# A change to a kernel

A Trainium2 kernel in Tile for eight cores. Each change is traced through the code before it is run; then its result is given, and at the end why.

## The inputs

From the reference program:

~~~python
kernel_name = 'mk_decoder_preln_d1_seqx_r4_de38f0'
~~~

The reference program's inputs, by name, type and shape, before any split over the cores:

~~~text
x: bfloat16 [2, 1024, 256]
ctx_768: bfloat16 [2, 64, 192]
L0_attn_Wq: bfloat16 [256, 256]
L0_attn_Wk: bfloat16 [256, 256]
L0_attn_Wv: bfloat16 [256, 256]
L0_attn_Wo: bfloat16 [256, 256]
L0_attn_W_down_kv: bfloat16 [256, 64]
L0_attn_W_up_k: bfloat16 [64, 256]
L0_attn_W_up_v: bfloat16 [64, 256]
L0_xattn_q_w: bfloat16 [256, 256]
L0_xattn_q_b: bfloat16 [256]
L0_xattn_kv_w: bfloat16 [192, 512]
L0_xattn_kv_b: bfloat16 [512]
L0_xattn_proj_w: bfloat16 [256, 256]
L0_xattn_proj_b: bfloat16 [256]
L0_ffn_Wr: bfloat16 [256, 16]
L0_ffn_Wg: bfloat16 [16, 256, 128]
L0_ffn_Wu: bfloat16 [16, 256, 128]
L0_ffn_Wd: bfloat16 [16, 128, 256]
L0_ffn_Sg: bfloat16 [256, 256]
L0_ffn_Su: bfloat16 [256, 256]
L0_ffn_Sd: bfloat16 [256, 256]
~~~

## The kernel

This version passes the check below.

~~~python
import ml_dtypes
import numpy as np
import concourse.bass as bass
from concourse import mybir
from concourse.libnrt import PhysicalAddress, get_dma_mask_from_physical, logical_to_physical_core_id
ACT = mybir.ActivationFunctionType
ALU = mybir.AluOpType
AX = mybir.AxisListType
F32 = mybir.dt.float32
BF = mybir.dt.bfloat16
F16 = mybir.dt.float16
U32 = mybir.dt.uint32
RATE = 0.01 * 0.01
SHIFT = 30.0
EPS = 1e-5
def input_shard_spec():
    return {"x": ("core_a", None, None), "ctx_768": ("core_a", None, None)}
def _tables():
    j = np.arange(1024, dtype=np.float64)
    f = np.zeros((4, 128, 1160), np.float64)
    for r in range(4):
        up = (j + 256 * r < 1024).astype(np.float64)
        up[:256] = 1.0
        plus = up * np.exp(-RATE * j)
        minus = (1 - up) * np.exp(RATE * (j - 1024))
        cols = np.r_[0:256, 392:1160]
        f[r, :64, cols] = plus[:, None]
        f[r, 64:, cols] = minus[:, None]
        f[r, 64:, 256:384] = np.exp(RATE * j[:128])
        f[r, :, 384:392] = (1.0 / (plus + minus)).reshape(8, 128).T
    i = np.arange(256, dtype=np.float64)
    sg = np.exp(RATE * np.stack([i, -i])) / 16.0
    g = np.repeat(sg, 64, axis=0)
    k = np.arange(128)
    small = np.zeros((128, 154))
    small[:, 0:128] = np.minimum(1.0, np.exp(2 * RATE * (k[:, None] - k[None, :])))
    small[k, 128 + k // 16] = 1
    small[k, 136 + k // 64] = 1
    small[:, 138:154] = np.arange(16)
    sel = np.zeros((128, 8, 2, 64))
    for h in range(16):
        sel[h, h // 2, h % 2, :] = -1
    f32 = lambda a, *s: np.ascontiguousarray(a.reshape(*s), dtype=np.float32)
    return (
        f32(f, 512, 1160),
        f32(g, 128, 256),
        f32(small, 128, 154),
        np.ascontiguousarray(sel.reshape(128, 1024)).astype(ml_dtypes.bfloat16),
        np.eye(128, dtype=np.float16),
        np.eye(128).astype(ml_dtypes.bfloat16),
    )
def kernel(tc, ins, outs):
    nc = tc.nc
    out = outs[0]
    V, S, G, T, SP = nc.vector, nc.scalar, nc.gpsimd, nc.tensor, nc.sync
    ftab, gtab, stab, selt, idt, idbt = [
        nc.inline_tensor(a, name=f"tab{n}") for n, a in enumerate(_tables())
    ]
    from contextlib import ExitStack
    with ExitStack() as es:
        cp = es.enter_context(tc.tile_pool(name="const", bufs=1))
        wp = es.enter_context(tc.tile_pool(name="work", bufs=2))
        fp = es.enter_context(tc.tile_pool(name="ffn", bufs=3))
        pp_ = es.enter_context(tc.tile_pool(name="probs", bufs=10))
        ps_o = es.enter_context(tc.tile_pool(name="ps_o", bufs=1, space=bass.MemoryType.PSUM))
        ps_m = es.enter_context(tc.tile_pool(name="ps_m", bufs=2, space=bass.MemoryType.PSUM))
        es_s = es.enter_context(ExitStack())
        ps_s = es_s.enter_context(tc.tile_pool(name="ps_s", bufs=2, space=bass.MemoryType.PSUM))
        def ctile(shape, dt, name):
            return cp.tile(shape, dt, name=name, tag=name)
        def mps(shape, dt=F32):
            return ps_m.tile(shape, dt, name="mps", tag="mps")
        x = ins["x"]
        pid = SP.partition_id()
        r4 = SP.snap(pid % 4)
        xr = [ctile([128, 2, 256], BF, f"xr{p}") for p in range(4)]
        def load_x(p):
            SP.dma_start(
                out=xr[p][:],
                in_=x[0, bass.ds(((r4 + p) % 4) * 256, 256), :].rearrange("(t p) d -> p t d", p=128),
            )
        def load(eng, shape, src, name, dt=BF):
            t = ctile(shape, dt, name)
            eng.dma_start(out=t[:], in_=src)
            return t
        wupk = ctile([128, 256], BF, "wupk")
        wupv = ctile([128, 256], BF, "wupv")
        fac = ctile([128, 1160], F32, "fac")
        mhalf = ctile([128, 2], F32, "mhalf")
        V.memset(mhalf[:], -0.5)
        ident = load(S, [128, 128], idt[:, :], "ident", F16)
        wk = load(S, [128, 2, 256], ins["L0_attn_Wk"].rearrange("(p j) n -> p j n", j=2), "wk")
        wv = load(S, [128, 2, 256], ins["L0_attn_Wv"].rearrange("(p j) n -> p j n", j=2), "wv")
        load_x(0)
        wd_ = load(G, [128, 2, 64], ins["L0_attn_W_down_kv"].rearrange("(m p) c -> p m c", p=128), "wdn")
        gt = load(G, [128, 256], gtab[:, :], "gt", F32)
        S.dma_start(out=wupk[0:64, :], in_=ins["L0_attn_W_up_k"][:, :])
        wq = load(SP, [128, 2, 256], ins["L0_attn_Wq"].rearrange("(p j) n -> p j n", j=2), "wq")
        small = load(S, [128, 154], stab[:, :], "small", F32)
        wact = ctile([128, 2], F32, "wact")
        S.activation(out=wact[:], in_=mhalf[:], func=ACT.Exp)
        mt, mk, mv_, iota = small[:, 0:128], small[:, 128:136], small[:, 136:138], small[:, 138:154]
        load_x(1)
        load_x(2)
        SP.dma_start(out=fac[:, 0:392], in_=ftab[bass.ds(r4 * 128, 128), 0:392])
        load_x(3)
        SP.dma_start(out=fac[:, 392:1160], in_=ftab[bass.ds(r4 * 128, 128), 392:1160])
        SP.dma_start(out=wupv[0:64, :], in_=ins["L0_attn_W_up_v"][:, :])
        SP.dma_start(out=wupv[64:128, :], in_=ins["L0_attn_W_up_v"][:, :])
        identb = load(SP, [128, 128], idbt[:, :], "identb", BF)
        ctx = load(SP, [64, 192], ins["ctx_768"][0], "ctx")
        kvw = ctile([128, 2, 512], BF, "kvw")
        SP.dma_start(out=kvw[:, 0, :], in_=ins["L0_xattn_kv_w"][0:128, :])
        SP.dma_start(out=kvw[0:64, 1, :], in_=ins["L0_xattn_kv_w"][128:192, :])
        brow = ctile([128, 4, 256], BF, "brow")
        wo = load(SP, [128, 2, 256], ins["L0_attn_Wo"].rearrange("(c p) n -> p c n", p=128), "wo")
        qw = load(SP, [128, 2, 256], ins["L0_xattn_q_w"].rearrange("(p j) n -> p j n", j=2), "qw")
        pw = load(SP, [128, 2, 256], ins["L0_xattn_proj_w"].rearrange("(c p) n -> p c n", p=128), "pw")
        sel = load(SP, [128, 8, 128], selt.rearrange("p (a b) -> p a b", a=8), "sel", BF)
        wr = load(SP, [128, 2, 16], ins["L0_ffn_Wr"].rearrange("(p j) e -> p j e", j=2), "wr")
        sgw = load(SP, [128, 2, 256], ins["L0_ffn_Sg"].rearrange("(p j) n -> p j n", j=2), "sgw")
        suw = load(SP, [128, 2, 256], ins["L0_ffn_Su"].rearrange("(p j) n -> p j n", j=2), "suw")
        sdw = load(SP, [128, 2, 256], ins["L0_ffn_Sd"].rearrange("(c p) n -> p c n", p=128), "sdw")
        wg, wu, wd = [], [], []
        for q in range(4):
            es4 = slice(4 * q, 4 * q + 4)
            wg.append(load(SP, [128, 4, 2, 128], ins["L0_ffn_Wg"][es4].rearrange("e (p j) n -> p e j n", j=2), f"wg{q}"))
            wu.append(load(SP, [128, 4, 2, 128], ins["L0_ffn_Wu"][es4].rearrange("e (p j) n -> p e j n", j=2), f"wu{q}"))
            wd.append(load(SP, [128, 4, 256], ins["L0_ffn_Wd"][es4].rearrange("e f n -> f e n"), f"wd{q}"))
        PEN = mybir.EngineType
        warm = ctile([128, 2], F32, "warm")
        V.memset(warm[:], 1.0)
        G.tensor_tensor(out=warm[:], in0=warm[:], in1=mhalf[:], op=ALU.pow)
        V.memset(wupk[64:128, :], 0.0)
        zer = ctile([128, 512], F16, "zer")
        V.memset(zer[:], 0.0)
        vaug = ctile([128, 8, 16, 17], F16, "vaug")
        V.memset(vaug[:, :, :, 16:17], 1.0)
        def ln_stats(srcs, name):
            n = len(srcs)
            fin = ln_front(srcs, name)
            return fin()
        def ln_front(srcs, name):
            n = len(srcs)
            st = wp.tile([128, n, 6], F32, name="st" + name, tag="st" + name)
            mv = wp.tile([128, n, 2], F32, name="mvv" + name, tag="mvv" + name)
            ve = wp.tile([128, n], F32, name="ve" + name, tag="ve" + name)
            rs = wp.tile([128, n], F32, name="rs" + name, tag="rs" + name)
            for i in range(n):
                V.bn_stats(out=st[:, i], in_=srcs[i])
            for i in range(n):
                V.bn_aggr(out=mv[:, i], in_=st[:, i])
            V.tensor_scalar(out=ve[:], in0=mv[:, :, 1], scalar1=EPS, scalar2=None, op0=ALU.add)
            def fin():
                G.tensor_tensor(out=rs[:], in0=ve[:], in1=mhalf[:, 0:n], op=ALU.pow)
                return [(mv[:, i, 0:1], rs[:, i : i + 1]) for i in range(n)]
            return fin
        def ln_apply(src, mean, rs, name, eng=V):
            xh = wp.tile([128, 256], F16, name="xh" + name, tag="xh" + name)
            eng.tensor_scalar(out=xh[:], in0=src, scalar1=mean, scalar2=rs, op0=ALU.subtract, op1=ALU.mult)
            return xh
        def ln_nb(mean, rs, name):
            nb = wp.tile([128, 1], F32, name="nb" + name, tag="nb" + name)
            V.tensor_scalar(out=nb[:], in0=mean, scalar1=rs, scalar2=-1.0, op0=ALU.mult, op1=ALU.mult)
            return nb
        def ln_apply_act(src, rs, nb, name):
            xh = wp.tile([128, 256], F16, name="xh" + name, tag="xh" + name)
            S.activation(out=xh[:], in_=src, func=ACT.Identity, bias=nb[:], scale=rs)
            return xh
        def ln_T(tp, xh):
            for j in range(2):
                T.transpose(tp[:, j, :], xh[:].rearrange("p (d j) -> p j d", j=2)[:, j, :], ident[:])
        def layernorm_T(src):
            ((mean, rs),) = ln_stats([src], "c")
            xh = ln_apply(src, mean, rs, "c")
            yield
            tp = mps([128, 2, 128], F16)
            ln_T(tp, xh)
            return tp
        xT = [ctile([128, 2, 256], F16, f"xT{p}") for p in range(4)]
        lat = [ctile([128, 256], F16, f"lat{p}") for p in range(4)]
        latb = ctile([128, 128], F16, "latb")
        qT = [ctile([128, 2, 128], F16, f"qT{t}") for t in range(2)]
        qa = [ctile([128, 16, 128], F16, f"qa{t}") for t in range(2)]
        bd = ctile([128, 2, 8, 2, 64], F16, "bd")
        wkvT = ctile([128, 2, 2, 128], F16, "wkvT")
        wkd = ctile([128, 2, 2, 64], F16, "wkd")
        def q_proj(t):
            qp = mps([128, 2, 128])
            for c in range(2):
                for j in range(2):
                    T.matmul(qp[:, c, :], wq[:, j, c * 128 : (c + 1) * 128], xT[0][:, j, t * 128 : (t + 1) * 128], start=(j == 0), stop=(j == 1))
            (V.tensor_copy if t else S.copy)(out=qT[t][:], in_=qp[:])
        def q_absorb(t, g):
            if t == 0 and g < 2:
                qp = ps_o.tile([128, 4, 128], F32, name=f"qp{g}", tag=f"o{g}")
            else:
                qp = mps([128, 4, 128])
            c = g // 2
            for hh in range(4):
                T.matmul(qp[:, hh, :], bd[:, c, 4 * (g % 2) + hh].rearrange("p a c -> p (a c)"), qT[t][:, c, :])
            V.tensor_tensor(out=qa[t][:, 4 * g : 4 * g + 4, :], in0=qp[:], in1=gt[:, t * 128 : (t + 1) * 128].unsqueeze(1).to_broadcast([128, 4, 128]), op=ALU.mult)
        def fcol(p):
            return 0 if p == 0 else 392 + (p - 1) * 256
        def lat_mm(p, cols, dup=False):
            lo, hi = cols
            lp = mps([128, hi - lo])
            for j in range(2):
                T.matmul(lp[:], wkd[:, j].rearrange("p a c -> p (a c)"), xT[p][:, j, lo:hi], start=(j == 0), stop=(j == 1))
            V.tensor_tensor(out=lat[p][:, lo:hi], in0=lp[:], in1=fac[:, fcol(p) + lo : fcol(p) + hi], op=ALU.mult)
            if dup:
                V.tensor_tensor(out=latb[:], in0=lp[:], in1=fac[:, 256:384], op=ALU.mult)
        def v_up(p):
            vp = mps([128, 2, 256])
            for t in range(2):
                T.matmul(vp[:, t, :], lat[p][:, t * 128 : t * 128 + 128], wupv[:])
            V.tensor_tensor(out=vaug[:, 2 * p : 2 * p + 2, :, 0:16], in0=vp[:].rearrange("p t (h d) -> p t h d", d=16), in1=fac[:, 384 + 2 * p : 386 + 2 * p].unsqueeze(2).unsqueeze(3).to_broadcast([128, 2, 16, 16]), op=ALU.mult)
        def dummy(n, rhs=None):
            rhs = zer[:] if rhs is None else rhs
            wt = ps_o.tile([128, 512], F32, name="wt", tag="o1")
            for _ in range(n):
                T.matmul(wt[:, 0 : rhs.shape[-1]], zer[:, 0:128], rhs)
        def prologue():
            dummy(5)
            tp = ps_s.tile([128, 2, 512], F32, name="s", tag="s")[:, 0].rearrange("p (m j d) -> p m j d", m=2, j=2)
            for m in range(2):
                for j in range(2):
                    T.matmul(tp[:, m, j, :], wk[:, j, m * 128 : (m + 1) * 128], ident[:], start=True, stop=False)
                    T.matmul(tp[:, m, j, :], wv[:, j, m * 128 : (m + 1) * 128], ident[:], start=False, stop=True)
            S.copy(out=wkvT[:], in_=tp)
            upT = mps([128, 2, 64])
            for c in range(2):
                T.matmul(upT[:, c, :], wupk[:, c * 128 : (c + 1) * 128], ident[:, 0:64])
            def mkbd(c):
                V.tensor_tensor(out=bd[:, c, :, 0, :], in0=upT[:, c, :].unsqueeze(1).to_broadcast([128, 8, 64]), in1=mk.unsqueeze(2).to_broadcast([128, 8, 64]), op=ALU.mult)
            def dupbd(c):
                V.tensor_copy(out=bd[:, c, :, 1, :], in_=bd[:, c, :, 0, :])
            dummy(1)
            wps = ps_s.tile([128, 2, 512], F32, name="s", tag="s")[:, 0, 0:128].rearrange("p (j c) -> p j c", j=2)
            for j in range(2):
                for m in range(2):
                    T.matmul(wps[:, j, :], wkvT[:, m, j, :], wd_[:, m, :], start=(m == 0), stop=(m == 1))
            S.copy(out=wkd[:], in_=wps.unsqueeze(2).to_broadcast([128, 2, 2, 64]))
            (s0,) = ln_stats([xr[0][:, 0, :]], "a0")
            (s1,) = ln_stats([xr[0][:, 1, :]], "a1")
            mkbd(0)
            xh0 = ln_apply(xr[0][:, 0, :], *s0, "a0")
            tp0 = mps([128, 2, 128], F16)
            ln_T(tp0, xh0)
            S.copy(out=xT[0][:, :, 0:128], in_=tp0[:])
            xh1 = ln_apply(xr[0][:, 1, :], *s1, "a1")
            tp1 = mps([128, 2, 128], F16)
            ln_T(tp1, xh1)
            dummy(2, xh1[:])
            dupbd(0)
            fin1 = ln_front([xr[1][:, 0, :], xr[1][:, 1, :]], "b1")
            b0, b1 = fin1()
            V.tensor_copy(out=xT[0][:, :, 128:256], in_=tp1[:])
            q_proj(0)
            mkbd(1)
            nbs = [ln_nb(*b, f"b1{i}") for i, b in enumerate((b0, b1))]
            xb = [ln_apply_act(xr[1][:, i, :], b[1], nbs[i], f"b1{i}") for i, b in enumerate((b0, b1))]
            q_absorb(0, 0)
            lat_mm(0, (128, 256))
            q_absorb(0, 1)
            tr(1, xb)
            dupbd(1)
        sts, xhs = {}, {}
        def st(p):
            sts[p] = ln_stats([xr[p][:, 0, :], xr[p][:, 1, :]], f"b{p}")
        def xh(p):
            xhs[p] = [ln_apply(xr[p][:, i, :], *sts[p][i], f"b{p}{i}", G if p == 3 else V) for i in range(2)]
        def tr(p, xhs):
            tp = mps([128, 2, 256], F16)
            for i in range(2):
                ln_T(tp[:, :, i * 128 : (i + 1) * 128], xhs[i])
            V.tensor_copy(out=xT[p][:], in_=tp[:])
        o_ps = {}
        def open_o(t):
            o = ps_o.tile([128, 16, 17], F32, name=f"o{t}", tag=f"o{t}")
            T.matmul(o[:].rearrange("p h d -> p (h d)"), zer[:, 0:128], zer[:, 0:272], start=True, stop=False, skip_group_check=True)
            o_ps[t] = o
        sd = [ctile([128, 16, 128], F32, f"sd{t}") for t in range(2)]
        def keys(t, kt):
            return latb[:] if (t == 1 and kt == 0) else lat[kt // 2][:, (kt % 2) * 128 : (kt % 2) * 128 + 128]
        def diag(t, g):
            ds = mps([128, 4, 128]) if t == 0 else ps_o.tile([128, 4, 128], F32, name="ds", tag="o0")
            T.matmul(ds[:].rearrange("p h q -> p (h q)"), keys(t, t), qa[t][:, 4 * g : 4 * g + 4, :].rearrange("p h q -> p (h q)"))
            V.tensor_tensor(out=sd[t][:, 4 * g : 4 * g + 4, :], in0=ds[:], in1=mt.unsqueeze(1).to_broadcast([128, 4, 128]), op=ALU.mult)
        def attn_p(t, kt, half):
            if kt == t:
                src = sd[t][:, 8 * half : 8 * half + 8, :].rearrange("p h q -> p (h q)")
            else:
                s = ps_s.tile([128, 2, 512], F32, name="s", tag="s")
                for gi in range(2):
                    g = 2 * half + gi
                    T.matmul(s[:, gi, :], keys(t, kt), qa[t][:, 4 * g : 4 * g + 4, :].rearrange("p h q -> p (h q)"))
                src = s[:].rearrange("p a n -> p (a n)")
            pr = pp_.tile([128, 8, 128], BF, name="pr", tag="pr")
            S.activation(out=pr[:].rearrange("p h q -> p (h q)"), in_=src, func=ACT.Exp, bias=-SHIFT)
            return pr
        def attn_o(t, kt, half, pr, last):
            for hh in range(8):
                h = half * 8 + hh
                T.matmul(o_ps[t][:, h, :], pr[:, hh, :], vaug[:, kt, h, :], start=False, stop=last, skip_group_check=True)
        def attn(t, kt, last):
            for half in range(2):
                attn_o(t, kt, half, attn_p(t, kt, half), last)
        def normalise(o, t, name):
            rl = wp.tile([128, 16], F32, name="rl", tag="rl")
            V.reciprocal(out=rl[:], in_=o[:, :, 16])
            on = wp.tile([128, 256], F16, name="on", tag="on")
            V.tensor_tensor(out=on[:].rearrange("p (h d) -> p h d", d=16), in0=o[:, :, 0:16], in1=rl[:].unsqueeze(2).to_broadcast([128, 16, 16]), op=ALU.mult)
            yield
            tp = mps([128, 2, 128], F16)
            for c in range(2):
                T.transpose(tp[:, c, :], on[:, c * 128 : (c + 1) * 128], ident[:])
            oT = wp.tile([128, 2, 128], F16, name="oT", tag="oT")
            V.tensor_copy(out=oT[:], in_=tp[:])
            yield
            return oT
        kbd = ctile([128, 2, 512], F16, "kbd")
        vbd = ctile([128, 8, 34], F16, "vbd")
        brow_ld = [(0, ins["L0_xattn_q_b"][:].unsqueeze(0)), (1, ins["L0_xattn_kv_b"][0:256].unsqueeze(0)), (2, ins["L0_xattn_kv_b"][256:512].unsqueeze(0)), (3, ins["L0_xattn_proj_b"][:].unsqueeze(0))]
        mpad = [ctile([128, 128], BF, f"mpad{t}") for t in range(2)]
        ones = ctile([128, 128], F16, "ones")
        cT = ctile([128, 2, 2, 64], BF, "cT")
        def more_consts():
            G.memset(kvw[64:128, 1, :], 0.0)
            G.memset(brow[:], 0.0)
            for i, src in brow_ld:
                SP.dma_start(out=brow[0:1, i, :], in_=src)
            G.memset(ones[:], 1.0)
            G.memset(cT[:], 0.0)
            for t in range(2):
                G.memset(mpad[t][:], 0.0)
        def cross_prep():
            ctp = mps([128, 2, 64], BF)
            T.transpose(ctp[:, 0, :], ctx[:, 0:128], identb[0:64, 0:64])
            T.transpose(ctp[0:64, 1, :], ctx[:, 128:192], identb[0:64, 0:64])
            V.tensor_copy(out=cT[:, 0, :, :], in_=ctp[:, 0, :].unsqueeze(1).to_broadcast([128, 2, 64]))
            V.tensor_copy(out=cT[0:64, 1, :, :], in_=ctp[0:64, 1, :].unsqueeze(1).to_broadcast([64, 2, 64]))
            yield
            for gg in range(2):
                kp = mps([128, 64])
                for c in range(2):
                    T.matmul(kp[:], kvw[:, c, gg * 128 : (gg + 1) * 128], cT[:, c, 0, :], start=(c == 0), stop=False)
                T.matmul(kp[:], brow[:, 1, gg * 128 : (gg + 1) * 128], ones[:, 0:64], start=False, stop=True)
                V.tensor_tensor(out=kbd[:, gg].rearrange("p (h k) -> p h k", k=64), in0=kp[:].unsqueeze(1).to_broadcast([128, 8, 64]), in1=mk.unsqueeze(2).to_broadcast([128, 8, 64]), op=ALU.mult)
            yield
            vp = mps([128, 256])
            for c in range(2):
                T.matmul(vp[:], cT[:, c].rearrange("p a k -> p (a k)"), kvw[:, c, 256:512], start=(c == 0), stop=False)
            T.matmul(vp[:], ones[:], brow[:, 2, :], start=False, stop=True)
            v5 = vbd[:].rearrange("p a (b d) -> p a b d", d=17)
            for b in range(2):
                V.tensor_scalar(out=v5[:, :, b, 0:16], in0=vp[:].rearrange("p (a b d) -> p a b d", b=2, d=16)[:, :, b, :], scalar1=mv_[:, b : b + 1], scalar2=None, op0=ALU.mult)
                V.tensor_copy(out=v5[:, :, b, 16:17], in_=mv_[:, b : b + 1].unsqueeze(1).to_broadcast([128, 8, 1]))
        x2 = [ctile([128, 256], F32, f"x2_{t}") for t in range(2)]
        xT3 = [ctile([128, 2, 128], F16, f"xT3_{t}") for t in range(2)]
        cw = [ctile([128, 16], F16, f"cw{t}") for t in range(2)]
        def chain(t):
            oT = yield from normalise(o_ps[t], t, "a")
            ap = mps([128, 256])
            for c in range(2):
                T.matmul(ap[:], oT[:, c, :], wo[:, c, :], start=(c == 0), stop=(c == 1))
            x1 = wp.tile([128, 256], F32, name="x1", tag="x1")
            V.tensor_tensor(out=x1[:], in0=ap[:], in1=xr[0][:, t, :], op=ALU.add)
            tp = yield from layernorm_T(x1[:])
            x2T = wp.tile([128, 2, 128], F16, name="x2T", tag="x2T")
            V.tensor_copy(out=x2T[:], in_=tp[:])
            yield
            qp = mps([128, 2, 128])
            for gg in range(2):
                for j in range(2):
                    T.matmul(qp[:, gg, :], qw[:, j, gg * 128 : (gg + 1) * 128], x2T[:, j, :], start=(j == 0), stop=False)
                T.matmul(qp[:, gg, :], brow[:, 0, gg * 128 : (gg + 1) * 128], ones[:], start=False, stop=True)
            q2 = wp.tile([128, 2, 128], F16, name="q2", tag="q2")
            V.tensor_scalar(out=q2[:], in0=qp[:], scalar1=0.25, scalar2=None, op0=ALU.mult)
            yield
            for gg in range(2):
                sn = mps([128, 8, 64])
                T.matmul(sn[:].rearrange("p h k -> p (h k)"), q2[:, gg, :], kbd[:, gg, :])
                V.tensor_reduce(out=mpad[t][:, gg * 8 : gg * 8 + 8], in_=sn[:], axis=AX.X, op=ALU.max)
            yield
            mtp = mps([128, 128], BF)
            T.transpose(mtp[:], mpad[t][:], identb[:])
            mT = wp.tile([128, 128], BF, name="mT", tag="mT")
            V.tensor_copy(out=mT[:], in_=mtp[:])
            yield
            p2 = wp.tile([128, 8, 128], BF, name="p2", tag="p2")
            for gg in range(2):
                st = mps([128, 4, 128])
                for a in range(4):
                    T.matmul(st[:, a, :], kbd[:, gg, a * 128 : (a + 1) * 128], q2[:, gg, :], start=True, stop=False)
                    T.matmul(st[:, a, :], sel[:, gg * 4 + a, :], mT[:], start=False, stop=True)
                S.activation(out=p2[:, gg * 4 : gg * 4 + 4, :], in_=st[:], func=ACT.Exp)
                yield
            o2 = mps([128, 16, 17])
            for a in range(8):
                T.matmul(o2[:, 2 * a : 2 * a + 2, :].rearrange("p h d -> p (h d)"), p2[:, a, :], vbd[:, a, :])
            oT2 = yield from normalise(o2, t, "b")
            pp = mps([128, 256])
            for c in range(2):
                T.matmul(pp[:], oT2[:, c, :], pw[:, c, :], start=(c == 0), stop=False)
            T.matmul(pp[:], ones[:], brow[:, 3, :], start=False, stop=True)
            V.tensor_tensor(out=x2[t][:], in0=pp[:], in1=x1[:], op=ALU.add)
            yield
            tp = yield from layernorm_T(x2[t][:])
            V.tensor_copy(out=xT3[t][:], in_=tp[:])
            yield
            rp = mps([128, 16])
            for j in range(2):
                T.matmul(rp[:], xT3[t][:, j, :], wr[:, j, :], start=(j == 0), stop=(j == 1))
            lg = wp.tile([128, 16], F32, name="lg", tag="lg")
            V.tensor_copy(out=lg[:], in_=rp[:])
            m8 = wp.tile([128, 8], F32, name="m8", tag="m8")
            V.max(out=m8[:], in_=lg[:])
            i8 = wp.tile([128, 8], U32, name="i8", tag="i8")
            V.max_index(out=i8[:], in_max=m8[:], in_values=lg[:])
            i8f = wp.tile([128, 2], F32, name="i8f", tag="i8f")
            V.tensor_copy(out=i8f[:], in_=i8[:, 0:2])
            nm = wp.tile([128, 1], F32, name="nm", tag="nm")
            V.tensor_scalar(out=nm[:], in0=m8[:, 0:1], scalar1=-1.0, scalar2=None, op0=ALU.mult)
            ex = wp.tile([128, 16], F32, name="ex", tag="ex")
            sm = wp.tile([128, 1], F32, name="sm", tag="sm")
            S.activation(out=ex[:], in_=lg[:], func=ACT.Exp, bias=nm[:], accum_out=sm[:])
            rsm = wp.tile([128, 1], F32, name="rsm", tag="rsm")
            V.reciprocal(out=rsm[:], in_=sm[:])
            s0 = wp.tile([128, 16], F32, name="s0", tag="s0")
            V.tensor_scalar(out=s0[:], in0=iota, scalar1=i8f[:, 0:1], scalar2=None, op0=ALU.is_equal)
            s1 = wp.tile([128, 16], F32, name="s1", tag="s1")
            V.scalar_tensor_tensor(out=s1[:], in0=iota, scalar=i8f[:, 1:2], in1=s0[:], op0=ALU.is_equal, op1=ALU.add)
            V.scalar_tensor_tensor(out=cw[t][:], in0=ex[:], scalar=rsm[:], in1=s1[:], op0=ALU.mult, op1=ALU.mult)
            yield
        ot = [ctile([128, 256], BF, f"ot{t}") for t in range(2)]
        cbs = [ctile([128, 16, 128], F16, f"cbs{t}") for t in range(2)]
        def cbcast(t, ps_g):
            for grp in range(4):
                cb = ps_g.tile([128, 4, 128], F32, name="gu", tag="gu")
                for e in range(4):
                    T.matmul(cb[:, e, :], cw[t][:, grp * 4 + e : grp * 4 + e + 1].to_broadcast([128, 128]), ident[:])
                (V.tensor_copy if t and grp % 2 else S.copy)(out=cbs[t][:, 4 * grp : 4 * grp + 4, :], in_=cb[:])
                yield
        def ffn(t, ps_g):
            y = ps_o.tile([128, 256], F32, name=f"y{t}", tag=f"o{t}")
            units = [(grp * 4, 4) for grp in range(4)] + [(None, 2)]
            pend = []
            nu = 0
            def down():
                nonlocal nu
                e0, n, h2 = pend.pop(0)
                for e in range(n):
                    rhs = sdw[:, e, :] if e0 is None else wd[e0 // 4][:, e, :]
                    T.matmul(y[:], h2[:, e, :], rhs, start=(nu == 0), stop=(nu == 17))
                    nu += 1
            for e0, n in units:
                def proj(wa, sa):
                    dst = ps_g.tile([128, n, 128], F32, name="gu", tag="gu")
                    for e in range(n):
                        for j in range(2):
                            lhs = sa[:, j, e * 128 : (e + 1) * 128] if e0 is None else wa[e0 // 4][:, e, j, :]
                            T.matmul(dst[:, e, :], lhs, xT3[t][:, j, :], start=(j == 0), stop=(j == 1))
                    return dst
                def ft(name, dt=BF):
                    return fp.tile([128, n, 128], dt, name=f"{name}{t}", tag=f"{name}{t}")
                gp = proj(wg, sgw)
                th, h1, us, h2 = ft("th", F16), ft("h1"), ft("us"), ft("h2")
                S.activation(out=th[:], in_=gp[:], func=ACT.Tanh, scale=0.5)
                V.scalar_tensor_tensor(out=h1[:], in0=th[:], scalar=1.0, in1=gp[:], op0=ALU.add, op1=ALU.mult)
                yield
                up = proj(wu, suw)
                S.activation(out=us[:], in_=up[:], func=ACT.Copy, scale=0.5)
                if e0 is not None:
                    uc = ft("uc")
                    if t:
                        V.tensor_tensor(out=uc[:], in0=us[:], in1=cbs[t][:, e0 : e0 + n, :], op=ALU.mult)
                    else:
                        for i in (0, 2):
                            G.tensor_tensor(out=uc[:, i : i + 2], in0=us[:, i : i + 2], in1=cbs[t][:, e0 + i : e0 + i + 2, :], op=ALU.mult)
                    us = uc
                V.tensor_tensor(out=h2[:], in0=h1[:], in1=us[:], op=ALU.mult)
                yield
                pend.append((e0, n, h2))
                if len(pend) > 2:
                    down()
                    yield
            while pend:
                down()
            V.tensor_tensor(out=ot[t][:], in0=y[:], in1=x2[t][:], op=ALU.add)
        every = [ctile([128, 8, 256], BF, f"every{t}") for t in range(2)]
        ov = out.rearrange("b (r t p) d -> p t (b r) d", t=2, p=128)
        def send(cc, t):
            S.dma_start(out=ov[:, t, 0, :], in_=ot[t][:])
            recv = cc.sems[t]
            for arm in tc.SwitchCoreId([mybir.EngineType.Pool, mybir.EngineType.SP], n=512):
                me = arm.logical % 8
                if me == 0:
                    cc.wait_entry_barrier(synchronizes=[every[t][:]])
                    inc = 0
                    for r in range(1, 8):
                        ph = logical_to_physical_core_id(arm.logical + r, arm.node_id_4, trn_type="TRN2")
                        inc += bin(get_dma_mask_from_physical(ph, int(arm) % 128)).count("1")
                    cc.wait_inc(recv, inc, acquire=[every[t][:]])
                    SP.dma_start(out=ov[:, t, 1:8, :], in_=every[t][:, 1:8, :])
                else:
                    ph = logical_to_physical_core_id(arm.logical - me, arm.node_id_4, trn_type="TRN2")
                    pa = PhysicalAddress.from_phys(ph, node_id=arm.node_id_4)
                    cc.remote_dma(
                        every[t][:, me, :], ot[t][:], remote_sem=recv, pid=pa.pnc, routing_id=pa.rid,
                        dma_engine_mask=get_dma_mask_from_physical(int(arm) % 128, ph),
                    )
        with tc.collective(replica_groups=[list(range(8))], shared_outs=[e[:] for e in every], sems=2) as cc:
            def run(*gens):
                gens = list(gens)
                while gens:
                    for g in list(gens):
                        if next(g, g) is g:
                            gens.remove(g)
            a_steps = [(1, 0), (2, 0), (3, 0), (1, 1), (2, 1), (3, 1), (4, 0), (5, 0), (4, 1), (5, 1), (6, 0), (0, 0), (7, 0), (6, 1), (0, 1), (7, 1)]
            b_steps = [(0, 0), (2, 0), (3, 0), (4, 0), (5, 0), (6, 0), (0, 1), (2, 1), (3, 1), (4, 1), (5, 1), (6, 1), (7, 0), (7, 1), (1, 0), (1, 1)]
            L = lambda f, *a, **k: (lambda: f(*a, **k))
            hooks = {
                0: [L(lat_mm, 1, (0, 256)), L(q_absorb, 0, 2), L(st, 2)],
                1: [L(open_o, 0), L(q_absorb, 0, 3), L(st, 3), L(xh, 2)],
                2: [lambda: tr(2, xhs[2]), L(lat_mm, 0, (0, 128), dup=True), L(xh, 3)],
                3: [L(lat_mm, 2, (0, 256)), L(v_up, 0)],
                4: [L(v_up, 1), L(q_proj, 1), more_consts],
                5: [L(q_absorb, 1, 0), L(v_up, 2)],
                6: [lambda: tr(3, xhs[3]), L(q_absorb, 1, 1), L(open_o, 1)],
                7: [L(lat_mm, 3, (0, 256)), L(diag, 0, 0)],
                8: [L(v_up, 3), L(diag, 0, 1)],
                9: [L(diag, 0, 2)],
                10: [L(diag, 0, 3)],
                11: [L(q_absorb, 1, 2)],
                12: [L(q_absorb, 1, 3)],
            }
            pend = []
            left = {0: 16, 1: 16}
            def flush():
                t, kt, h, pr = pend.pop(0)
                left[t] -= 1
                attn_o(t, kt, h, pr, left[t] < 2)
            with tc.manual_schedule(engines={PEN.DVE, PEN.Activation, PEN.Pool}):
                prologue()
                for i, (kt, h) in enumerate(a_steps):
                    pend.append((0, kt, h, attn_p(0, kt, h)))
                    for f in hooks.get(i, []):
                        f()
                    if len(pend) > 4:
                        flush()
                while pend:
                    flush()
            run(cross_prep())
            run(chain(0))
            for i, (kt, h) in enumerate(b_steps):
                pend.append((1, kt, h, attn_p(1, kt, h)))
                if 9 <= i < 13:
                    diag(1, i - 9)
                if len(pend) > 2:
                    flush()
            while pend:
                flush()
            es_s.close()
            ps_g = es.enter_context(tc.tile_pool(name="ps_g", bufs=4, space=bass.MemoryType.PSUM))
            run(chain(1))
            run(cbcast(0, ps_g))
            run(ffn(0, ps_g))
            run(cbcast(1, ps_g))
            run(ffn(1, ps_g))
            send(cc, 0)
            send(cc, 1)
~~~

## The check

Each version is built for the chip and then run in the instruction-level simulator with its race detector on. The run must end, and the outputs must be finite and agree with the reference within bounds. A version can fail by a data race, a semaphore race, a deadlock, NaN or inf, wrong values, a read of memory that it has not written, or a refusal by the build. The simulator fills memory that was never written with NaN and refuses most reads of bytes that still belong to an earlier tile. Tile gives a tile its slot at its first write; tiles of one tag take their slots in the order in which the code first writes them, while other ready work may be reordered; a deadlock over slots is found when the kernel is built.

## Change 1, to the kernel above

~~~diff
--- before.py
+++ after.py
@@ -217,7 +217,7 @@
             V.tensor_tensor(out=vaug[:, 2 * p : 2 * p + 2, :, 0:16], in0=vp[:].rearrange("p t (h d) -> p t h d", d=16), in1=fac[:, 384 + 2 * p : 386 + 2 * p].unsqueeze(2).unsqueeze(3).to_broadcast([128, 2, 16, 16]), op=ALU.mult)
         def dummy(n, rhs=None):
             rhs = zer[:] if rhs is None else rhs
-            wt = ps_o.tile([128, 512], F32, name="wt", tag="o1")
+            wt = ps_o.tile([128, 512], F32, name="wt", tag="o1") if rhs is zer or not keep else mps([128, 512])
             for _ in range(n):
                 T.matmul(wt[:, 0 : rhs.shape[-1]], zer[:, 0:128], rhs)
         def prologue():
@@ -400,6 +400,8 @@
             for a in range(8):
                 T.matmul(o2[:, 2 * a : 2 * a + 2, :].rearrange("p h d -> p (h d)"), p2[:, a, :], vbd[:, a, :])
             oT2 = yield from normalise(o2, t, "b")
+            if t:
+                keep.append(oT2)
             pp = mps([128, 256])
             for c in range(2):
                 T.matmul(pp[:], oT2[:, c, :], pw[:, c, :], start=(c == 0), stop=False)
@@ -409,6 +411,8 @@
             tp = yield from layernorm_T(x2[t][:])
             V.tensor_copy(out=xT3[t][:], in_=tp[:])
             yield
+        keep = []
+        def router(t):
             rp = mps([128, 16])
             for j in range(2):
                 T.matmul(rp[:], xT3[t][:, j, :], wr[:, j, :], start=(j == 0), stop=(j == 1))
@@ -432,12 +436,11 @@
             s1 = wp.tile([128, 16], F32, name="s1", tag="s1")
             V.scalar_tensor_tensor(out=s1[:], in0=iota, scalar=i8f[:, 1:2], in1=s0[:], op0=ALU.is_equal, op1=ALU.add)
             V.scalar_tensor_tensor(out=cw[t][:], in0=ex[:], scalar=rsm[:], in1=s1[:], op0=ALU.mult, op1=ALU.mult)
-            yield
         ot = [ctile([128, 256], BF, f"ot{t}") for t in range(2)]
         cbs = [ctile([128, 16, 128], F16, f"cbs{t}") for t in range(2)]
         def cbcast(t, ps_g):
             for grp in range(4):
-                cb = ps_g.tile([128, 4, 128], F32, name="gu", tag="gu")
+                cb = mps([128, 4, 128]) if t else ps_g.tile([128, 4, 128], F32, name="gu", tag="gu")
                 for e in range(4):
                     T.matmul(cb[:, e, :], cw[t][:, grp * 4 + e : grp * 4 + e + 1].to_broadcast([128, 128]), ident[:])
                 (V.tensor_copy if t and grp % 2 else S.copy)(out=cbs[t][:, 4 * grp : 4 * grp + 4, :], in_=cb[:])
@@ -564,9 +567,15 @@
             es_s.close()
             ps_g = es.enter_context(tc.tile_pool(name="ps_g", bufs=4, space=bass.MemoryType.PSUM))
             run(chain(1))
+            router(0)
             run(cbcast(0, ps_g))
             run(ffn(0, ps_g))
+            dummy(5, keep[0][:].rearrange("p c q -> p (c q)"))
+            router(1)
+            f1 = ffn(1, ps_g)
+            next(f1)
+            next(f1)
             run(cbcast(1, ps_g))
-            run(ffn(1, ps_g))
+            run(f1)
             send(cc, 0)
             send(cc, 1)
~~~

### Trace

1. The diff, hunk by hunk.
   - `dummy`: the target `wt` becomes `ps_o` tag `o1` or a `mps` tile, chosen by `rhs is zer or not keep`.
   - `chain`: for t=1, `oT2` (pool `work`, tag `oT`, bufs 2) is appended to `keep`.
   - `chain`/`router`: the tail of `chain` (`rp` through `cw[t]`) becomes a plain function `router(t)`; `keep = []` is defined in front of it.
   - The last `yield` of the old tail is dropped.
   - `cbcast`: `cb` for t=1 comes from `mps` (tag `mps`, 2 banks) in place of `gu` (4 banks).
   - The tail of the kernel: `router(0)` before `cbcast(0)`; after `ffn(0)` come five dummy matmuls on `keep[0]`, `router(1)`, two `next(f1)`, `cbcast(1)`, `run(f1)`.

2. `dummy` in the prologue: is `keep` bound, and which branch is taken? `keep = []` runs in the kernel's body before the `with tc.collective` block calls `prologue()`, so the closure resolves. In the call `dummy(5)`, `rhs` is `zer[:]`, an access pattern and not the object `zer`, so `rhs is zer` is false; `not keep` is true because the list is empty. The tile is therefore the old `o1` tile for `dummy(5)`, `dummy(1)` and `dummy(2, xh1[:])`. Nothing changes there.

3. The late dummy: `dummy(5, keep[0][:].rearrange("p c q -> p (c q)"))`. `keep` holds one element, since `if t:` is true only in `chain(1)`. The rhs is [128, 256] F16 in SBUF, the stationary operand is `zer[:, 0:128]` in F16, and the output is `wt[:, 0:256]` in F32, 1024 bytes inside one 2 KiB bank. These are legal for TensorE. Are the bytes of `oT2` still its own? Tiles of tag `oT` are written four times: chain(0) "a", chain(0) "b", chain(1) "a", chain(1) "b". With bufs 2 the fourth is the last, so no later tile takes its slot, and a release depends on all accessors, this read included. Its writer is `V.tensor_copy(out=oT[:], in_=tp[:])` in `normalise`, earlier in the code. The result is never read, and the `mps` slot is released after the fifth matmul.

4. `router`: do its names exist outside `chain`? It uses `xT3`, `wr`, `iota`, `cw`, `mps`, `wp`, all of the kernel's scope; `s0`, `s1`, `ex`, `sm` are its own locals. `chain` no longer refers to any of them. `chain` still has `yield`s, so `run` still accepts it; `router` has none and is called directly, so it executes at once. `xT3[0]` is a `const` tile with its own tag, written in chain(0) by `V.tensor_copy(out=xT3[t][:], in_=tp[:])`, and remains for `router(0)`. `xT3[1]` likewise comes from chain(1) before `router(1)`. Each `work` tag in the router gets two tiles in all with bufs 2. `cw[0]` is written before `cbcast(0)` reads it, and `cw[1]` before `cbcast(1)` does.

5. `cbcast(1)` on `mps`: `[128, 4, 128]` F32 is 512 × 4 = 2048 bytes, exactly one bank. Four trips use two slots alternately, each with the reader `V.tensor_copy` or `S.copy` following in the same trip. Both VectorE and ScalarE may read PSUM, per the Trainium skill's PSUM page. Could a slot cycle arise with `router(1)` or the dummy? Their `mps` tiles, `wt` and `rp`, have their last accesses earlier in the code, `rp` being read by `V.tensor_copy(out=lg[:], in_=rp[:])`. Those accesses need nothing from `cbcast(1)`. No cycle.

6. The split of `ffn(1)`. `f1 = ffn(1, ps_g)` runs nothing. The first `next(f1)` creates `y` (tag `o1`, not yet written), enters `units[0] = (0, 4)`, and does `gp = proj(wg, sgw)`, the `ft` tiles, the Tanh and `h1`, and stops at the first `yield`. These read `xT3[1]` and `wg[0]`, both written. Nothing of `cbs` is touched yet.

7. The second `next(f1)` resumes after that yield: `up = proj(wu, suw)`, then `S.activation(out=us[:], in_=up[:], func=ACT.Copy, scale=0.5)`. Where does it stop? The next `yield` stands after `V.tensor_tensor(out=h2[:], in0=h1[:], in1=us[:], op=ALU.mult)`. Between them is `if e0 is not None:`, and e0 = 0 is not None. With t = 1 the branch taken is `V.tensor_tensor(out=uc[:], in0=us[:], in1=cbs[t][:, e0 : e0 + n, :], op=ALU.mult)`, that is `cbs[1][:, 0:4, :]`.

8. Who has written `cbs[1][:, 0:4, :]` by then? The only writer of `cbs[t]` is the copy in `cbcast`: `out=cbs[t][:, 4 * grp : 4 * grp + 4, :]`. `cbcast(0)` wrote `cbs[0]`, a separate `const` tile with the tag `cbs0`. `cbcast(1)` is run only on the line after the second `next(f1)`. No memset fills `cbs[1]`. So the read of groups 0 to 3 precedes its first write in program order.

9. Could Tile's dependency tracking put the write first? Its dependencies follow the order of the code: a read followed by a write is WAR, which makes the later copy of grp 0 wait for the multiply, never the reverse. The read is therefore of bytes that nobody has written under this name, on any schedule. `cbs1` is a `const` tag with bufs 1 and gets its slot at its first write, which lies behind the read.

10. The remaining units: `run(f1)` resumes with `pend.append((0, 4, h2))`, then unit (4, 4) reads `cbs[1][:, 4:8, :]`, by now written by `cbcast(1)` grp 1; units 8 and 12 likewise, and (None, 2) skips the multiply. The `fp` tags with bufs 3 keep their order. Only experts 0 to 3 of t=1 are affected. The accumulation into `y`, `start=(nu == 0)` to `stop=(nu == 17)`, is unaltered.

11. Weighing. The dummy, the router move and the `mps` change close on their lines. The one fault is certain: the multiply in the second `next(f1)` takes `cbs[1][:, 0:4, :]` before `cbcast(1)` exists in the stream. NaN in `h2`, then `y` and `ot[1]`, would be the consequence, but the unwritten read itself comes first. The forecast is a read of never-written memory.

Verdict before the run: it reads memory that it has not written, or goes out of bounds (chance of passing: 2 in 100).

### Result

The version read memory that it had not written, or went out of bounds.

~~~text
concourse.bass_interp.WorkerFailure: Worker process crashed during simulation: 1 (exit code 1), 2 (exit code 1), 3 (exit code 1), 4 (exit code 1), 5 (exit code 1), 6 (exit code 1), 7 (exit code 1), 8 (exit code 1)
Worker 1 raised RuntimeError: Attempt to read data for sbuf tensor cbs1_240 (id: 82) accessed memory that's uninitialized
(The other workers' errors are in this exception's `raised`, and on stderr.)
~~~

## Trying a fix

Steps 7 to 9 found it: `cbs1_240` in the message is `cbs[1]`, whose columns 0:4 the second `next(f1)` reads before `run(cbcast(1, ps_g))`. A stop before that multiply is needed; a `yield` after the `us` copy keeps both projections ahead of the broadcast.

~~~diff
--- before.py
+++ after.py
@@ -475,4 +475,5 @@
                 up = proj(wu, suw)
                 S.activation(out=us[:], in_=up[:], func=ACT.Copy, scale=0.5)
+                yield
                 if e0 is not None:
                     uc = ft("uc")
~~~

The second `next(f1)` now stops after `us`, so `cbcast(1)` writes all sixteen groups of `cbs[1]` before `run(f1)` reads any. The extra `yield` changes no order inside `run(ffn(0, ps_g))`, a lone generator. Unit 0 holds `gp` and `up` in two of four `gu` banks, and the broadcast uses `mps`, so no slot cycle appears. The remaining risk is a fault hidden in the late dummy or the bank rotation, which seems small. Chance of passing: 94 in 100.

The patched version passed the check.

The pass confirms that the read of `cbs[1]` ahead of its first write was the fault; the patched version was not run on a chip. The patch cures it and gives up only unit 0's multiply and `h2` ahead of the broadcast. Running one step of `cbcast(1, ps_g)` before the second `next(f1)` would also do. The forecast's "all sixteen groups" is false: `cbcast` writes four groups of four experts. The run tested all hunks together.

## Why change 1 failed

The rule is that Tile takes its dependencies from the order of the code: a write that stands after a read can only be made to wait for that read. In the kernel before the change, `run(cbcast(1, ps_g))` stood before `run(ffn(1, ps_g))`, so every multiply had its factors written first.

A chip would be harmed: by the code, the first four experts of the t=1 half would be scaled by whatever bytes lay in that memory, with wrong outputs likely (not run).

The trace in hindsight. Steps 7 to 9 decided it, and they hold but for one phrase: the slice `0:4` that step 8 calls "groups 0 to 3" is experts 0 to 3, which `cbcast` writes as group 0 alone. The recounts hold: 4 `oT` tiles over 2 buffers, 2048 bytes for a `cb` tile, 18 matmuls into `y`. The pass of the patched version bears out steps 3 to 5 for the simulator: the late dummy, `router` and `cbcast(1)` on `mps` stand in it unchanged, though no run tested one of them alone.

To carry over. When a generator is advanced by hand ahead of another producer, count to which `yield` each `next` runs and check that every tile read up to there already has its writer earlier in the code.
